# A change to a kernel

A Trainium2 kernel in raw Bass. Each change is traced through the code before it is run; then its result is given, and at the end why.

## The inputs

From the reference program:

~~~python
kernel_name = 'mk_early_fusion_d1_tok_img768_r4_a693d9'
~~~

The reference program's inputs, by name, type and shape:

~~~text
x: float32 [64, 12, 224, 224]
txt: float32 [64, 32, 192]
L0_tok_channel_weights: float32 [12, 192]
L0_attn_norm_scale: float32 [192]
L0_attn_norm_bias: float32 [192]
L0_attn_W_attn: float32 [192, 576]
L0_attn_b_attn: float32 [576]
L0_attn_W_proj: float32 [192, 192]
L0_attn_b_proj: float32 [192]
L0_attn_sinks: float32 [12]
L0_attn_rezero: float32 [1]
L0_ffn_gate_w: float32 [8, 192]
L0_ffn_w13: float32 [8, 1024, 192]
L0_ffn_w2: float32 [8, 192, 512]
L0_ffn_norm_w: float32 [8, 192]
~~~

## The kernel

This version passes the check below. Parts that the changes do not touch are left out, as marked.

~~~python
import math
from contextlib import ExitStack
import numpy as np
import concourse.bass as bass
from concourse import mybir
IMG, PATCH, CH = 224, 16, 12
SIDE = IMG // PATCH
HALF = PATCH // 2
XP = CH * HALF
XF = 2 * IMG
BANDS = ((0, 5), (5, 10), (10, SIDE))
NG = len(BANDS)
D = 192
HEADS, HD = 12, 16
PAIRS = HEADS // 2
TXT = 32
T = SIDE * SIDE + TXT
TT = T // 2
IMG1 = SIDE * SIDE - TT
C = D // 2
C1 = C + 1
E, TOPK, HID = 8, 2, 512
NEG = -1e30
FAR = 1 << 20
RW = 204
COL_W, COL_ID = D, D + E
LN_EPS, RMS_EPS = 1e-5, 1e-6
SUB = 4
ROWS = TT * SUB
def capacity(tokens):
    return int(math.ceil(1.25 * TOPK * tokens / E))
# ... lines 32 to 57 left out
    for par in range(2):
# ... lines 59 to 72 left out
CONST_NAMES = ["cos", "sin", "ident", "mask_q0", "mask_k", "sel", "split", "small",
               "before", "filler"]
class Batch:
    def __init__(self, half, par, lag=0):
        self.par = (par - lag) % 2
        self.half = half + (par - lag) // 2
        self.b = 2 * half + (par - lag)
    def ago(self, n):
        return Batch(self.half, self.par, n)
def wait(eng, sem, value):
    if not (isinstance(value, int) and value <= 0):
        eng.wait_ge(sem, value)
def hold(eng, sem, value, held):
    if not (isinstance(value, int) and value <= 0):
        eng.wait_ge(sem, value)
        eng.sem_inc(held, 1)
def build(nc, x, txt, chan_w, norm_scale, norm_bias, w_attn, b_attn, w_proj, b_proj, sinks,
# ... lines 90 to 92 left out
    ALU, ACT, AX = mybir.AluOpType, mybir.ActivationFunctionType, mybir.AxisListType
    B = x.shape[0]
    TOKENS = B * T
    CAP = capacity(TOKENS)
    SLOTS = E * CAP
    FILLS = CAP // T
    TILES = CAP // ROWS
    assert FILLS * T == CAP and TILES * ROWS == CAP and TILES % 2 == 0 and B % 2 == 0
    assert CAP % (2 * T) == 0
    moe_rows = nc.dram_tensor("moe_rows", [SLOTS + 2 * ROWS, RW], fp32).ap()
    ctx = ExitStack()
    with ctx:
        def sb(name, shape, dt=fp32):
            return ctx.enter_context(nc.sbuf_tensor(name, shape, dt))
        def sem(name):
            return ctx.enter_context(nc.semaphore(name))
        bank = [ctx.enter_context(nc.psum_tensor(f"bank{i}", [128, 512], fp32)) for i in range(8)]
# ... lines 110 to 121 left out
        before = sb("before", [TT, TT], bf16)
# ... lines 123 to 154 left out
        pieces = sb("pieces", [128, 16 * HID + 4 * ROWS], fp32r)
        QF, KF = HEADS * T, PAIRS * 2 * (TT + 1)
        assert 2 * (QF + KF) <= 16 * HID + 4 * ROWS
        q_t = [pieces[:, QF * i:QF * (i + 1)].rearrange("p (a n) -> p a n", a=HEADS) for i in range(2)]
        k_t = [pieces[:, 2 * QF + KF * i:2 * QF + KF * (i + 1)].rearrange("p (a t n) -> p a t n", a=PAIRS, t=2)
               for i in range(2)]
        top = sb("top", [TT, 2, HEADS])
        shift = sb("shift", [TT, 2, 128])
        shift_hi = sb("shift_hi", [128, T], fp32r)
        shift_t = sb("shift_t", [128, T], fp32r)
        prob = sb("prob", [128, HEADS * T])
        staging, start = {}, 0
        for name, rows, width in (("mask_q0", TT, 4 * TT), ("mask_k", TT, 4 * TT), ("sel", 128, HEADS * (TT + 1)),
                                  ("before", TT, TT), ("sink_col", 128, HEADS)):
            staging[name] = prob[0:rows, start:start + width]
            start += width
        prob0 = prob[0:TT + 1, :].rearrange("p (a n) -> p a n", a=HEADS)
        prob1 = sb("prob1", [TT, HEADS, TT])
        y_t = sb("y_t", [128, 3, T])
        rden = sb("rden", [TT, 2, HEADS])
        yn = sb("yn", [TT, 2, 2, C1])
        yn_t = sb("yn_t", [C1, 2, T])
        h2 = [sb(f"h2_{i}", [TT, 2, D]) for i in range(2)]
        st2 = sb("st2", [TT, 2, 6])
        mv2 = sb("mv2", [TT, 2, 2])
        rstd2 = sb("rstd2", [TT, 2])
        scaled2 = sb("scaled2", [TT, 2])
        shifted2 = sb("shifted2", [TT, 2])
        var2 = sb("var2", [TT, 2])
        row = [sb(f"row{i}", [TT, 2, RW]) for i in range(2)]
        xf_t = sb("xf_t", [C, 2, T])
        best = sb("best", [TT, 2, 8])
        best_i = sb("best_i", [TT, 2, 8], u32)
        best_f = bank[7][0:TT, 32:36]
        place = bank[7][0:TT, 48:48 + 2 * E].rearrange("p (t e) -> p t e", t=2)
        gexp = sb("gexp", [TT, 2])
        gden = sb("gden", [TT, 2])
        gw = bank[7][0:TT, 36:40]
        hot = sb("hot", [TT, 2, 2, E])
        counts = [sb(f"counts{i}", [TT, 3, E], bf16) for i in range(2)]
        seen, hot_sum = ([c[:, rows, :] for c in counts] for rows in (0, slice(1, 3)))
        over = sb("over", [TT, 2, E])
        pick = sb("pick", [TT, 2, 2, E])
        wpick = sb("wpick", [TT, 2, 2, E])
        slot_f = sb("slot_f", [TT, 4])
        slot = [sb(f"slot{i}", [TT, 4], u32) for i in range(2)]
        token = sb("token", [TT, 2])
        taken = 0
        def view(parts, a, b):
            nonlocal taken
            taken += a * b
            assert taken <= 2 * SIDE * XF
            return arena[0:parts, taken - a * b:taken].rearrange("p (a b) -> p a b", a=a)
        w_raw = view(128, 2, 2 * HID)
        xr = [view(TT, SUB, RW) for _ in range(2)]
        z = view(TT, SUB, 256)
        act_g = view(128, 2, ROWS)
        hid = view(128, 4, ROWS)
        xw = view(TT, SUB, D)
        ys = [view(TT, SUB, D) for _ in range(2)]
        nw = sb("nw", [128, 2])
# ... lines 216 to 238 left out
        h2_stored = [sem(f"h2_stored{i}") for i in range(2)]
        scattered = [sem(f"scattered{i}") for i in range(2)]
        spare_set = sem("spare_set")
        x_folded = sem("x_folded")
# ... lines 243 to 246 left out
        ln1_step, ln1_done = sem("ln1_step"), sem("ln1_done")
        xn_turned, xn_ready = sem("xn_turned"), sem("xn_ready")
        qk_made = [sem(f"qk_made{t}") for t in range(2)]
        v_made, v_ready = sem("v_made"), sem("v_ready")
        qk_read = [sem(f"qk_read{t}") for t in range(2)]
        qk_rotated = [sem(f"qk_rotated{t}") for t in range(2)]
        qk_high = [sem(f"qk_high{t}") for t in range(2)]
        qk_low = [sem(f"qk_low{t}") for t in range(2)]
        qk_turned = [sem(f"qk_turned{k}") for k in range(6)]
        qk_placed = [sem(f"qk_placed{k}") for k in range(6)]
        scored = [sem(f"scored{k}") for k in range(9)]
        maxed = [sem(f"maxed{k}") for k in range(9)]
        shift_made = sem("shift_made")
        shift_turned, shift_rounded, shift_ready = (sem(n) for n in ("shift_turned", "shift_rounded", "shift_ready"))
        scored_t = [sem(f"scored_t{k}") for k in range(9)]
        probed = [sem(f"probed{k}") for k in range(9)]
        attended = [sem(f"attended{g}") for g in range(3)]
        y_copied = sem("y_copied")
        y_turned = [sem(f"y_turned{t}") for t in range(2)]
        den_ready = sem("den_ready")
        y_normed = sem("y_normed")
        yn_turned, yn_ready = sem("yn_turned"), sem("yn_ready")
        projected, h2_made = sem("projected"), sem("h2_made")
        ln2_step, ln2_done = sem("ln2_step"), sem("ln2_done")
        xf_turned, xf_ready = sem("xf_turned"), sem("xf_ready")
        gated, ranked, gate_exp = (sem(n) for n in ("gated", "ranked", "gate_exp"))
        indexed = sem("indexed")
        hots_summed, ranks_made = sem("hots_summed"), sem("ranks_made")
        route_step = sem("route_step")
        weights_made, row_whole = sem("weights_made"), sem("row_whole")
        seen_counted = sem("seen_counted")
        routed = sem("routed")
        w_loaded = sem("w_loaded")
        w_rounded = sem("w_rounded")
        w_split = sem("w_split")
        rows_loaded = [sem(f"rows_loaded{i}") for i in range(2)]
        squared, rms_sum, rms_made, z_scaled, z_made = (sem(n) for n in ("squared", "rms_sum", "rms_made", "z_scaled", "z_made"))
        za_turned, zb_turned = sem("za_turned"), sem("zb_turned")
        za_rounded, zb_rounded = sem("za_rounded"), sem("zb_rounded")
        za_split, zb_split = sem("za_split"), sem("zb_split")
        gate_up = sem("gate_up")
        silued = sem("silued")
        hid_made, hid_high, hid_low = sem("hid_made"), sem("hid_high"), sem("hid_low")
        down = sem("down")
        numbered, x_weighted, y_weighted = sem("numbered"), sem("x_weighted"), sem("y_weighted")
        added = [sem(f"added{i}") for i in range(2)]
        N_SMALL = 22
        def setup_sync(sp):
            for dst, src in (
                (cos[:, :, :], const["cos"]), (sin[:, :, :], const["sin"]), (ident[:, :], const["ident"]),
                (split[:, :], const["split"]), (small[:, :], const["small"]),
                (filler[:, :, :, :], const["filler"]),
                (scale_col[:, :], norm_scale.rearrange("(c p) -> p c", p=C)),
                (bias_col[:, :], norm_bias.rearrange("(c p) -> p c", p=C)),
                (w_qkv[0:C, :, :], w_attn.rearrange("(c p) n -> p c n", p=C)),
                (b_row, b_attn.rearrange("(a n) -> a n", a=1)),
                (rez[:, :], rezero.rearrange("(a n) -> a n", a=1).to_broadcast([C1, 1])),
                (sink_tok[:, :], sinks.rearrange("(a n) -> a n", a=1).to_broadcast([TT, HEADS])),
                (gate[:, :, :], gate_t.rearrange("(c p) n -> p c n", p=C)),
            ):
                with nc.allow_non_contiguous_dma(reason="columns of a few vectors"):
# ... lines 308 to 332 left out
        def load_image(sp, at):
            wait(sp, x_pooled, NG * (at.b - 1))
            for r in range(HALF):
                sp.dma_start(xin[at.par][CH * r:CH * (r + 1), :, :], x_img[at.b, r, :, :, :]).then_inc(x_loaded[at.par], 16)
        def load_text(sp, at):
            wait(sp, ln1_done, at.b - 1)
            wait(sp, h_kept, at.b - 1)
            sp.dma_start(h[at.par][IMG1:TT, 1, :], txt[at.b, :, :]).then_inc(txt_loaded[at.par], 16)
        def fill_slots(sp, at):
            wait(sp, filled[at.par], 16 * at.half)
            sp.dma_start(rows_e[at.b, :, :, :],
                         filler[:, at.par, :, :].bitcast(fp32).rearrange("p s n -> p (s n)")
                         .unsqueeze(1).to_broadcast([TT, E, 2 * RW])).then_inc(filled[at.par], 16)
        def store_h2(sp, at):
            sp.wait_ge(h2_made, at.b + 1)
            sp.dma_start(out_b[at.b, :, :, :], h2[at.par][:, :, :]).then_inc(h2_stored[at.par], 16)
        def setup_vector(dve):
            n = 0
            def done(ins):
                nonlocal n
                n += 1
                ins.then_inc(step0, 1)
# ... lines 355 to 359 left out
            for tile in (w_qkv[C:C1, :, :], pieces[:, 0:2 * QF].bitcast(fp32), k_t[0][:, :, :, TT:TT + 1].bitcast(fp32), k_t[1][:, :, :, TT:TT + 1].bitcast(fp32),
                         shift[:, :, :], counts[0][:, :, :], counts[1][:, :, :], val[0][:, :, :, :], val[1][:, :, :, :], row[0][:, :, :],
                         row[1][:, :, :]):
                nc.vector.memset(tile, 0.0)
            done(nc.vector.memset(ones[:, :], 1.0))
# ... lines 365 to 399 left out
        def setup_tensor(pe):
            pe.wait_ge(loaded, 16 * N_SMALL)
            for half in range(2):
                for c in range(2):
                    last = nc.tensor.matmul(bank[half][0:1, 0:288], bias_col[:, c:c + 1],
                                            w_qkv[0:C, c, 288 * half:288 * (half + 1)],
                                            start=(c == 0), stop=(c == 1))
            last.then_inc(fold_done, 1)
            pe.wait_ge(prepared, 1)
            pe.wait_ge(bias_placed, 16)
        ROUTE = 9
        RING = [({"S": "score_t", "C": "score", "T": "turn"}[item[0]], int(item[1])) for item in
                "S0 C0 S1 C1 S2 C2 S3 C3 S4 C4 S5 C5 S6 S7 C6 S8 C7 C8 T0 T1 T2 T3 T4 T5".split()]
        TURNS = (0, 3, 1, 4, 2, 5)
        def pool_image(dve, at, g):
            if g == 0:
                wait(dve, h_summed, at.b - 1)
            dve.wait_ge(x_folded, NG * at.b + g + 1)
            lo, hi = BANDS[g]
            ins = nc.vector.tensor_reduce(
                pooled[at.par][:, SIDE * lo:SIDE * hi],
                xin[at.par][:, lo:hi, 0:IMG].rearrange("p i (j c) -> p i j c", c=PATCH), AX.X, ALU.add)
            ins.then_inc(x_pooled, 1)
        norm1 = (st1, mv1, var1, scaled1, rstd1, shifted1, ln1_step, ln1_done)
        norm2 = (st2, mv2, var2, scaled2, rstd2, shifted2, ln2_step, ln2_done)
        def row_stats(dve, at, src, norm):
            stats, mv, _, _, _, _, step, _ = norm
            wait(dve, step, 6 * at.b)
            for t in range(2):
                ins = nc.vector.bn_stats(stats[:, t, :], src[:, t, :])
            ins.then_inc(step, 1)
            hold(dve, step, 6 * at.b + 1, held)
            for t in range(2):
                ins = nc.vector.bn_aggr(mv[:, t, :], stats[:, t, :])
            ins.then_inc(step, 1)
        def norm1_stats(dve, at):
            dve.wait_ge(h_copied, at.b + 1)
            dve.wait_ge(txt_loaded[at.par], 16 * (at.half + 1))
            row_stats(dve, at, h[at.par], norm1)
        def rotate(dve, at, t):
            n = at.b + 1
            dve.wait_ge(qk_made[t], n)
            wait(dve, qk_low[t], at.b)
            src = bank[6][0:TT, 0:2 * D]
            nc.vector.tensor_tensor(rot_c[:, t, :].rearrange("p (a k) -> p a k", k=8), src.rearrange("p (a k) -> p a k", k=8),
                                    cos[:, t, :].unsqueeze(1).to_broadcast([TT, 48, 8]), ALU.mult)
            nc.vector.tensor_tensor(rot_s[:, t, :].rearrange("p (a k) -> p a k", k=16), src.rearrange("p (a k) -> p a k", k=16),
                                    sin[:, t, :].unsqueeze(1).to_broadcast([TT, 24, 16]), ALU.mult).then_inc(qk_read[t], 1)
        def place_q(act, at, r):
            act.wait_ge(qk_turned[r], at.b + 1)
            if r == 0:
                wait(act, scored_t[8], at.b - 1)
            k = TURNS[r]
            src = bank[bank_of("turn", r)]
            for side in range(2):
                lo = slice(64 * side, 64 * side + 64)
                dst = q_t[at.par][lo, :, :].rearrange("p (a s) n -> p a s n", s=2)[:, 2 * k:2 * k + 2, side, :]
                ins = nc.scalar.activation(dst, src[lo, 0:4 * TT].rearrange("p (a n) -> p a n", a=2), ACT.Copy)
            ins.then_inc(qk_placed[r], 1)
        def place_k(dve, at, r):
            dve.wait_ge(qk_turned[r], at.b + 1)
            if r == 1:
                wait(dve, scored_t[8], at.b - 1)
            kk = TURNS[r] - 3
            dst = k_t[at.par][:, 2 * kk:2 * kk + 2, :, 0:TT].rearrange("p a t n -> p (a t) n")
            src = bank[bank_of("turn", r)][:, 0:4 * TT].rearrange("p (a n) -> p a n", a=4)
            nc.vector.tensor_copy(dst, src).then_inc(qk_placed[r], 1)
        def max_scores(dve, at, k):
            n = at.b + 1
            dve.wait_ge(scored[k], n)
            if k == 0:
                wait(dve, shift_made, at.b)
            if k < 3:
                dst, src = top[:, 0, 4 * k:4 * k + 4], bank[bank_of("score", k)][0:TT, 0:4 * TT].rearrange("p (a n) -> p a n", a=4)
            else:
                kk = k - 3
                dst, src = top[:, 1, 2 * kk:2 * kk + 2], bank[bank_of("score", k)][0:TT, 0:2 * T].rearrange("p (a n) -> p a n", a=2)
            nc.vector.tensor_reduce(dst, src, AX.X, ALU.max).then_inc(maxed[k], 1)
        def make_shift(dve, at):
            n = at.b + 1
            dve.wait_ge(maxed[8], n)
            wait(dve, shift_turned, at.b)
            nc.vector.tensor_tensor(shift[:, :, 0:2 * HEADS].rearrange("p t (c a) -> p t c a", c=2),
                                    top[:, :, :].unsqueeze(2).to_broadcast([TT, 2, 2, HEADS]),
                                    sink_top.unsqueeze(1).unsqueeze(1).to_broadcast([TT, 2, 2, HEADS]),
                                    ALU.max).then_inc(shift_made, 1)
        def split_shift(dve, at):
            dve.wait_ge(shift_rounded, at.b + 1)
            wait(dve, scored_t[8], at.b)
            nc.vector.scalar_tensor_tensor(out=shift_t[:, :], in0=shift_hi[:, :].bitcast(fp32), scalar=split[:, 2:3],
                                           in1=bank[7][:, 0:T], op0=ALU.mult, op1=ALU.add).then_inc(shift_ready, 1)
# ... lines 491 to 502 left out
        def residual(dve, at):
            n = at.b + 1
            dve.wait_ge(projected, n)
            dve.wait_ge(h_kept, n)
            wait(dve, ln2_done, at.b - 1)
            wait(dve, h2_stored[at.par], 16 * at.half)
            nc.vector.tensor_tensor(h2[at.par][:, :, :], bank[5][0:TT, 0:2 * D].rearrange("p (t n) -> p t n", t=2),
                                    h_keep[at.par][:, :, :], ALU.add).then_inc(h2_made, 1)
        def norm2_stats(dve, at):
            dve.wait_ge(h2_made, at.b + 1)
            row_stats(dve, at, h2[at.par], norm2)
        def choose(dve, at):
            n = at.b + 1
            hold(dve, gated, n, held)
            for t in range(2):
                ins = nc.vector.max(best[:, t, :], bank[7][0:TT, E * t:E * (t + 1)])
            ins.then_inc(ranked, 1)
            hold(dve, ranked, n, held)
            for t in range(2):
                ins = nc.vector.max_index(best_i[:, t, :], best[:, t, :], bank[7][0:TT, E * t:E * (t + 1)])
            ins.then_inc(indexed, 1)
            dve.wait_ge(indexed, n)
            nc.vector.tensor_copy(best_f.rearrange("p (t k) -> p t k", t=2), best_i[:, :, 0:2]).then_inc(route_step, 1)
            dve.wait_ge(route_step, ROUTE * at.b + 1)
            nc.vector.tensor_tensor(hot[:, :, :, :].rearrange("p t k e -> p (t k) e"),
                                    small[0:TT, E:2 * E].unsqueeze(1).to_broadcast([TT, 4, E]),
                                    best_f.unsqueeze(2).to_broadcast([TT, 4, E]),
                                    ALU.is_equal).then_inc(route_step, 1)
            dve.wait_ge(route_step, ROUTE * at.b + 2)
            wait(dve, seen_counted, at.b)
            with nc.allow_low_precision(reason="whole numbers up to 128"):
                nc.vector.tensor_reduce(hot_sum[at.par], hot[:, :, :, :].rearrange("p t k e -> p t e k"), AX.X, ALU.add).then_inc(hots_summed, 1)
        def weigh(dve, at):
            n = at.b + 1
            first, second = (gw.rearrange("p (t k) -> p t k", t=2)[:, :, i] for i in range(2))
            dve.wait_ge(gate_exp, n)
            dve.wait_ge(ranks_made, n)
            nc.vector.tensor_scalar(gden[:, :], gexp[:, :], 1.0, None, ALU.add).then_inc(route_step, 1)
            dve.wait_ge(route_step, ROUTE * at.b + 7)
            nc.vector.reciprocal(first, gden[:, :]).then_inc(route_step, 1)
            dve.wait_ge(route_step, ROUTE * at.b + 8)
            nc.vector.tensor_tensor(second, gexp[:, :], first, ALU.mult).then_inc(weights_made, 1)
            dve.wait_ge(weights_made, n)
            nc.vector.tensor_tensor(wpick[:, :, :, :].rearrange("p t k e -> p (t k) e"), hot[:, :, :, :].rearrange("p t k e -> p (t k) e"),
                                    gw.unsqueeze(2).to_broadcast([TT, 4, E]), ALU.mult).then_inc(route_step, 1)
            dve.wait_ge(route_step, ROUTE * at.b + 9)
            nc.vector.tensor_reduce(row[at.par][:, :, COL_W:COL_W + E], wpick[:, :, :, :].rearrange("p t k e -> p t e k"), AX.X, ALU.add)
            nc.vector.tensor_copy(row[at.par][:, :, COL_ID:COL_ID + 1].bitcast(u32).rearrange("p a b -> p (a b)"),
                                  token[:, :]).then_inc(row_whole, 1)
            dve.wait_ge(row_whole, n)
            nc.vector.tensor_scalar(token[:, :], token[:, :], float(T), None, ALU.add)
        def assign(dve, at):
            n = at.b + 1
            dve.wait_ge(ranks_made, n)
            ranks = bank[7][0:TT, 0:2 * E].rearrange("p (t e) -> p t e", t=2)
            nc.vector.tensor_scalar(over[:, :, :], ranks, float(CAP), float(FAR), ALU.is_ge, ALU.mult).then_inc(route_step, 1)
            dve.wait_ge(route_step, ROUTE * at.b + 3)
            nc.vector.tensor_tensor(place, ranks, over[:, :, :], ALU.add).then_inc(route_step, 1)
            dve.wait_ge(route_step, ROUTE * at.b + 4)
            nc.vector.tensor_tensor(pick[:, :, :, :], hot[:, :, :, :],
                                    place.unsqueeze(2).to_broadcast([TT, 2, 2, E]), ALU.mult).then_inc(route_step, 1)
            dve.wait_ge(route_step, ROUTE * at.b + 5)
            nc.vector.tensor_reduce(slot_f[:, :], pick[:, :, :, :].rearrange("p t k e -> p (t k) e"), AX.X,
                                    ALU.add).then_inc(route_step, 1)
            dve.wait_ge(route_step, ROUTE * at.b + 6)
            nc.vector.scalar_tensor_tensor(out=slot[at.par][:, :], in0=best_f, scalar=float(CAP), in1=slot_f[:, :],
                                           op0=ALU.mult, op1=ALU.add).then_inc(routed, 1)
            with nc.allow_low_precision(reason="whole numbers up to 128"):
                nc.vector.tensor_reduce(seen[1 - at.par], counts[at.par][:, :, :].rearrange("p r e -> p e r"), AX.X, ALU.add).then_inc(seen_counted, 1)
        def fold_image(pool, at, g):
            pool.wait_ge(x_loaded[at.par], 16 * HALF * (at.half + 1))
            lo, hi = BANDS[g]
            nc.gpsimd.tensor_tensor(xin[at.par][:, lo:hi, 0:IMG], xin[at.par][:, lo:hi, 0:IMG], xin[at.par][:, lo:hi, IMG:XF],
                                    ALU.add).then_inc(x_folded, 1)
        def inverse_std(pool, at, norm):
            _, mv, var, scaled, rstd, shifted, step, done = norm
            mean, spread2 = (mv[:, :, i:i + 1].rearrange("p a b -> p (a b)") for i in range(2))
            pool.wait_ge(step, 6 * at.b + 2)
            wait(pool, done, at.b)
            nc.gpsimd.tensor_tensor(var[:, :], spread2, ln_eps[:, 0:2], ALU.add).then_inc(step, 1)
            pool.wait_ge(step, 6 * at.b + 3)
            nc.gpsimd.tensor_tensor(rstd[:, :], var[:, :], minus_half[:, 0:2], ALU.pow).then_inc(step, 1)
            pool.wait_ge(step, 6 * at.b + 4)
            nc.gpsimd.tensor_tensor(scaled[:, :], mean, rstd[:, :], ALU.mult).then_inc(step, 1)
            pool.wait_ge(step, 6 * at.b + 5)
            nc.gpsimd.tensor_tensor(shifted[:, :], zeros2[:, :], scaled[:, :], ALU.subtract).then_inc(step, 1)
        def add_rotation(pool, at, t):
            pool.wait_ge(qk_read[t], at.b + 1)
            for half in range(2):
                c, sn = (r[:, t, :].rearrange("p (a s k) -> p a s k", s=2, k=8)[:, :, i, :]
                         for r, i in ((rot_c, half), (rot_s, 1 - half)))
                ins = nc.gpsimd.tensor_tensor(c, c, sn, ALU.add)
            ins.then_inc(qk_rotated[t], 1)
        def low_parts(pool, at, t):
            pool.wait_ge(qk_high[t], at.b + 1)
            for hi, lo, of, first in piece_views(t):
                ins = nc.gpsimd.tensor_tensor(lo, of, first.bitcast(fp32), ALU.subtract)
            ins.then_inc(qk_low[t], 1)
        def piece_views(t):
            for side in range(2):
                heads = slice(HEADS * side, HEADS * (side + 1))
                of = rot_c[:, t, D * side:D * (side + 1)].rearrange("p (a k) -> p a k", k=HD)
                of, first = (v.unsqueeze(2).to_broadcast([TT, HEADS, 2, HD]) for v in (of, qk[:, t, heads, 0, :]))
                if side == 0:
                    parts = qk[:, t, heads, :, :].rearrange("p a (c s) k -> p a s c k", s=2)
                else:
                    parts = qk[:, t, heads, :, :].rearrange("p a (s c) k -> p a s c k", s=2)
                yield parts[:, :, 0, :, :], parts[:, :, 1, :, :], of, first
        def high_parts(act, at, t):
            act.wait_ge(qk_rotated[t], at.b + 1)
            wait(act, qk_turned[5], at.b)
            for hi, lo, of, first in piece_views(t):
                ins = nc.scalar.activation(hi, of, ACT.Copy)
            ins.then_inc(qk_high[t], 1)
        def copy_h(act, at):
            n = at.b + 1
            act.wait_ge(h_summed, n)
            wait(act, ln1_done, at.b - 1)
            wait(act, h_kept, at.b - 1)
            nc.scalar.activation(h[at.par][:, 0, :], bank[6][0:TT, 0:D], ACT.Copy)
            nc.scalar.activation(h[at.par][0:IMG1, 1, :], bank[6][0:IMG1, D:2 * D], ACT.Copy).then_inc(h_copied, 1)
        def norm1_apply(act, at):
            act.wait_ge(ln1_step, 6 * (at.b + 1))
            wait(act, xn_turned, at.b)
            for t in range(2):
                ins = nc.scalar.activation(xn[:, t, :, 0:C], h[at.par][:, t, :].rearrange("p (c k) -> p c k", c=2),
                                           ACT.Identity, scale=rstd1[:, t:t + 1], bias=shifted1[:, t:t + 1])
            ins.then_inc(ln1_done, 1)
        def norm2_apply(act, at):
            act.wait_ge(ln2_step, 6 * (at.b + 1))
            wait(act, scattered[at.par], 64 * at.half)
            for t in range(2):
                ins = nc.scalar.activation(row[at.par][:, t, 0:D], h2[at.par][:, t, :], ACT.Identity,
                                           scale=rstd2[:, t:t + 1], bias=shifted2[:, t:t + 1])
            ins.then_inc(ln2_done, 1)
        def keep_h(act, at):
            act.wait_ge(h_copied, at.b + 1)
            act.wait_ge(txt_loaded[at.par], 16 * (at.half + 1))
            wait(act, h2_made, at.b - 1)
            nc.scalar.activation(h_keep[at.par][:, :, :], h[at.par][:, :, :], ACT.Copy).then_inc(h_kept, 1)
        def copy_xn(act, at):
            act.wait_ge(xn_turned, at.b + 1)
            wait(act, v_made, at.b)
            nc.scalar.activation(xn_t[:, :, :], bank[6][0:C1, 0:2 * T].rearrange("p (c n) -> p c n", c=2),
                                 ACT.Copy).then_inc(xn_ready, 1)
        def copy_v(act, at):
            act.wait_ge(v_made, at.b + 1)
            wait(act, attended[2], at.b - 1)
            nc.scalar.activation(val[at.par][0:TT, :, :, 0:HD].rearrange("p t a k -> p (t a) k"),
                                 bank[6][0:TT, 0:2 * D].rearrange("p (a k) -> p a k", k=HD), ACT.Copy).then_inc(v_ready, 1)
        def round_shift(act, at):
            act.wait_ge(shift_turned, at.b + 1)
            wait(act, shift_ready, at.b)
            nc.scalar.activation(shift_hi[:, :], bank[7][:, 0:T], ACT.Copy).then_inc(shift_rounded, 1)
        def exp_scores(act, at, k):
            g, m = divmod(k, 3)
            act.wait_ge(scored_t[k], at.b + 1)
            if m == 0:
                wait(act, attended[g], at.b)
            src = bank[bank_of("score_t", k)]
            if m < 2:
                p = 2 * g + m
                nc.scalar.activation(prob0[:, 2 * p:2 * p + 2, :], src[0:TT + 1, 0:2 * T].rearrange("p (a n) -> p a n", a=2),
                                     ACT.Exp, scale=0.25).then_inc(probed[k], 1)
            else:
                nc.scalar.activation(prob1[:, 4 * g:4 * g + 4, :], src[0:TT, 0:4 * TT].rearrange("p (a n) -> p a n", a=4),
                                     ACT.Exp, scale=0.25).then_inc(probed[k], 1)
        def copy_y(act, at):
            act.wait_ge(attended[2], at.b + 1)
            wait(act, y_turned[1], at.b)
            nc.scalar.activation(y_t[:, 0:2, :], bank[4][:, 0:2 * T].rearrange("p (a n) -> p a n", a=2), ACT.Copy)
            nc.scalar.activation(y_t[:, 2, :], bank[5][:, 0:T], ACT.Copy).then_inc(y_copied, 1)
        def copy_yn(act, at):
            act.wait_ge(yn_turned, at.b + 1)
            wait(act, projected, at.b)
            nc.scalar.activation(yn_t[:, :, :], bank[4][0:C1, 0:2 * T].rearrange("p (c n) -> p c n", c=2),
                                 ACT.Copy).then_inc(yn_ready, 1)
        def copy_xf(act, at):
            act.wait_ge(xf_turned, at.b + 1)
            wait(act, gated, at.b)
            nc.scalar.activation(xf_t[:, :, :], bank[7][0:C, 0:2 * T].rearrange("p (c n) -> p c n", c=2),
                                 ACT.Copy).then_inc(xf_ready, 1)
        def exp_gap(act, at):
            act.wait_ge(ranked, at.b + 1)
            wait(act, weights_made, at.b)
            for t in range(2):
                ins = nc.scalar.activation(gexp[:, t:t + 1], best[:, t, 0:1], ACT.Exp, scale=-1.0, bias=best[:, t, 1:2])
            ins.then_inc(gate_exp, 1)
        def sum_channels(pe, at):
            n = at.b + 1
            pe.wait_ge(x_pooled, NG * n)
            wait(pe, v_ready, at.b)
            for t, (lo, hi) in enumerate(((0, TT), (TT, SIDE * SIDE))):
                ins = nc.tensor.matmul(bank[6][0:hi - lo, D * t:D * (t + 1)], pooled[at.par][:, lo:hi], chan[:, :],
                                       start=True, stop=True)
            ins.then_inc(h_summed, 1)
        def turn_xn(pe, at):
            n = at.b + 1
            pe.wait_ge(ln1_done, n)
            for c in range(2):
                for t in range(2):
                    ins = nc.tensor.transpose(bank[6][0:C1, T * c + TT * t:T * c + TT * (t + 1)], xn[:, t, c, :], ident[0:TT, 0:TT])
            ins.then_inc(xn_turned, 1)
        def make_qk(pe, at, t):
            n = at.b + 1
            pe.wait_ge(xn_ready, n)
            if t == 1:
                pe.wait_ge(qk_read[0], n)
            for c in range(2):
                ins = nc.tensor.matmul(bank[6][0:TT, 0:2 * D], xn_t[:, c, TT * t:TT * (t + 1)], w_qkv[:, c, 0:2 * D],
                                       start=(c == 0), stop=(c == 1))
            ins.then_inc(qk_made[t], 1)
        def make_v(pe, at):
            n = at.b + 1
            pe.wait_ge(qk_read[1], n)
            for t in range(2):
                for c in range(2):
                    ins = nc.tensor.matmul(bank[6][0:TT, D * t:D * (t + 1)], xn_t[:, c, TT * t:TT * (t + 1)],
                                           w_qkv[:, c, 2 * D:3 * D], start=(c == 0), stop=(c == 1))
            ins.then_inc(v_made, 1)
        def bank_of(kind, k):
            return RING.index((kind, k)) % 4
# ... lines 725 to 773 left out
        def turn_shift(pe, at):
            n = at.b + 1
            pe.wait_ge(shift_made, n)
            wait(pe, routed, at.b - 1)
            for t in range(2):
                ins = nc.tensor.transpose(bank[7][:, TT * t:TT * (t + 1)], shift[:, t, :], ident[0:TT, 0:TT])
            ins.then_inc(shift_turned, 1)
# ... lines 781 to 819 left out
        def after(at, n=1):
            return min(at.b + 1 + n, B) if isinstance(at.b, int) else at.b + 1 + n
        def turn_y(pe, at, t):
            n = at.b + 1
            if t == 0:
                pe.wait_ge(y_copied, n)
            for g in range(3):
                ins = nc.tensor.transpose(bank[4 + t][0:TT, 128 * g:128 * (g + 1)], y_t[:, g, TT * t:TT * (t + 1)], ident[:, :])
            ins.then_inc(y_turned[t], 1)
        def turn_yn(pe, at):
            n = at.b + 1
            pe.wait_ge(y_normed, 2 * n)
            for c in range(2):
                for t in range(2):
                    ins = nc.tensor.transpose(bank[4][0:C1, T * c + TT * t:T * c + TT * (t + 1)], yn[:, t, c, :], ident[0:TT, 0:TT])
            ins.then_inc(yn_turned, 1)
        def project(pe, at):
            n = at.b + 1
            pe.wait_ge(yn_ready, n)
            for t in range(2):
                for c in range(2):
                    ins = nc.tensor.matmul(bank[5][0:TT, D * t:D * (t + 1)], yn_t[:, c, TT * t:TT * (t + 1)], w_out[:, c, :],
                                           start=(c == 0), stop=(c == 1))
            ins.then_inc(projected, 1)
        def turn_xf(pe, at):
            n = at.b + 1
            pe.wait_ge(ln2_done, n)
            pe.wait_ge(shift_ready, after(at))
            for c in range(2):
                for t in range(2):
                    ins = nc.tensor.transpose(bank[7][0:C, T * c + TT * t:T * c + TT * (t + 1)], row[at.par][:, t, C * c:C * (c + 1)],
                                              ident[0:TT, 0:TT])
            ins.then_inc(xf_turned, 1)
        def gate_logits(pe, at):
            n = at.b + 1
            pe.wait_ge(xf_ready, n)
            for t in range(2):
                for c in range(2):
                    ins = nc.tensor.matmul(bank[7][0:TT, E * t:E * (t + 1)], xf_t[:, c, TT * t:TT * (t + 1)], gate[:, c, :],
                                           start=(c == 0), stop=(c == 1))
            ins.then_inc(gated, 1)
        def rank(pe, at):
            n = at.b + 1
            pe.wait_ge(hots_summed, n)
            wait(pe, seen_counted, at.b)
            first, second = bank[7][0:TT, 0:E], bank[7][0:TT, E:2 * E]
            nc.tensor.matmul(first, before[:, :], hot_sum[at.par][:, 0, :], start=True, stop=False)
            nc.tensor.matmul(first, ones[:, :], seen[at.par], start=False, stop=True)
            nc.tensor.matmul(second, before[:, :], hot_sum[at.par][:, 1, :], start=True, stop=False)
            nc.tensor.matmul(second, ones[:, :], hot_sum[at.par][:, 0, :], start=False, stop=False)
            nc.tensor.matmul(second, ones[:, :], seen[at.par], start=False, stop=True).then_inc(ranks_made, 1)
        def step_tensor(pe, p, a, m, t, z):
            def ring(items):
                for c, k in items.split():
                    if c == "S" and t:
                        score_t(pe, a, m, t, int(k))
                    elif c == "C" and m:
                        score(pe, a, m, t, int(k))
                    elif c == "T" and a:
                        turn_qk(pe, a, m, t, int(k))
            ring("S0 C0")
# ... lines 881 to 918 left out
            if t:
                turn_yn(pe, t)
        def step_scalar(act, p, a, m, t, z):
            def exps(items):
                for k in items.split():
                    if t:
                        exp_scores(act, t, int(k))
            exps("0")
            if a:
                norm1_apply(act, a)
            exps("1 2")
            if a:
                copy_xn(act, a)
            exps("3")
            if z:
                norm2_apply(act, z)
            exps("4")
            if z:
                copy_xf(act, z)
            if a:
                high_parts(act, a, 0)
            if m:
                keep_h(act, m)
            exps("5")
            if z:
                exp_gap(act, z)
            exps("6")
            if a:
                high_parts(act, a, 1)
            exps("7 8")
            if a:
                place_q(act, a, 0)
            if t:
                copy_y(act, t)
            if m:
                round_shift(act, m)
            if a:
                place_q(act, a, 2)
                copy_v(act, a)
                place_q(act, a, 4)
            if p:
                copy_h(act, p)
            if t:
                copy_yn(act, t)
        def step_vector(dve, p, a, m, t, z):
            def maxima(items):
                for k in items.split():
                    if m:
                        max_scores(dve, m, int(k))
            if a:
                norm1_stats(dve, a)
            maxima("0")
            if z:
                residual(dve, z)
                norm2_stats(dve, z)
            maxima("1 2")
            if p:
                pool_image(dve, p, 0)
            if a:
                rotate(dve, a, 0)
            maxima("3")
# ... lines 980 to 1007 left out
        PEEL = 6
        def batches(half, par, known=None):
            return [Batch(half, par, lag) if known is None or 0 <= known - lag < B else None for lag in range(5)]
        def steps(eng, step):
            def one(half, par, known):
                step(eng, *batches(half, par, 2 * half + par if known else None))
            for i in range(PEEL):
                one(i // 2, i % 2, True)
            with eng.Fori(PEEL // 2, B // 2) as half:
                one(half, 0, False)
                one(half, 1, False)
            for i in range(B, B + 4):
                one(i // 2, i % 2, True)
        def pass1_sync(sp):
            def one(half, par, fill, known=None):
                p, _, _, _, z = batches(half, par, known)
                if known is None or known + 1 < B:
                    load_image(sp, Batch(half, par, -1))
                if z:
                    store_h2(sp, z)
                if p:
                    load_text(sp, p)
                if fill:
                    fill_slots(sp, p)
# ... lines 1032 to 1052 left out
                    fold_image(pool, p, 1)
                if a:
                    add_rotation(pool, a, 0)
                    add_rotation(pool, a, 1)
                    low_parts(pool, a, 0)
                    low_parts(pool, a, 1)
                if p:
                    fold_image(pool, p, 2)
                if gone:
                    scatter_waits(pool, gone, fill)
                if known is not None and known >= B:
                    scatter_waits(pool, z, fill)
            for i in range(PEEL):
                one(i // 2, i % 2, i)
            with pool.Fori(PEEL // 2, FILLS // 2) as half:
                one(half, 0, fill=True)
                one(half, 1, fill=True)
            with pool.Fori(FILLS // 2, B // 2) as half:
                one(half, 0, fill=False)
                one(half, 1, fill=False)
            for i in range(B, B + 4):
                one(i // 2, i % 2, i)
        def scatter_waits(pool, z, fill):
            if fill or (fill is None and z.b < FILLS):
                pool.wait_ge(filled[z.par], 16 * (z.half + 1))
            else:
                pool.wait_ge(filled[z.par], 16 * (FILLS // 2))
            scatter_rows(pool, z)
        def scatter_rows(pool, at):
            pool.wait_ge(row_whole, at.b + 1)
            hold(pool, routed, at.b + 1, held)
            for t in range(2):
                for k in range(TOPK):
                    nc.gpsimd.indirect_dma_start(
                        out=moe_rows[0:SLOTS, :],
                        out_offset=bass.IndirectOffsetOnAxis(ap=slot[at.par][:, 2 * t + k:2 * t + k + 1], axis=0),
                        in_=row[at.par][:, t, :], in_offset=None, bounds_check=SLOTS - 1, oob_is_err=False,
                    ).then_inc(scattered[at.par], 16)
        rows_n = moe_rows.rearrange("(n p s) w -> n p s w", p=TT, s=SUB)
        def load_expert(sp, e, par):
            for dst, src in ((w_raw[:, 0, :], w13_t[e, 0:128, :]), (w_raw[0:64, 1, :], w13_t[e, 128:D, :]),
                             (w_raw[64:128, 1, :], w13_t[e, 128:D, :]),
                             (nw[:, 0:1], norm_w_t[e, 0:128, :]), (nw[0:64, 1:2], norm_w_t[e, 128:D, :]),
                             (nw[64:128, 1:2], norm_w_t[e, 128:D, :]),
                             (w_dn[par][:, :, :], w2_t[e, :, :].rearrange("(j p) n -> p j n", p=128))):
                sp.dma_start(dst, src).then_inc(w_loaded, 16)
        def load_rows(sp, n, par):
            sp.dma_start(xr[par][:, :, :], rows_n[n, :, :, :]).then_inc(rows_loaded[par], 16)
        WP = 6
        def weight_piece(par, i):
            if i < 4:
                c, cols = i // 2, slice(HID * (i % 2), HID * (i % 2 + 1))
                return w_raw[:, c, cols], w_hi[par][:, c, cols], w_lo[par][:, c, cols], nw[:, c:c + 1]
            js = slice(2 * (i - 4), 2 * (i - 4) + 2)
            return w_dn[par][:, js, :], w_dn2[par][:, js, 0, :], w_dn2[par][:, js, 1, :], None
        def round_expert(act, e, par, i):
            if i == 0:
                act.wait_ge(w_loaded, 112 * (e + 1))
                wait(act, down, TILES * (e - 1))
                if isinstance(e, int) and e == 0:
                    act.wait_ge(scored_t[8], B)
            raw, hi, _, scale = weight_piece(par, i)
            if scale is None:
                ins = nc.scalar.activation(hi, raw, ACT.Copy)
            else:
                ins = nc.scalar.activation(hi, raw, ACT.Copy, scale=scale)
            ins.then_inc(w_rounded, 1)
        def split_expert(dve, e, par, i):
            dve.wait_ge(w_rounded, WP * e + i + 1)
            raw, hi, lo, scale = weight_piece(par, i)
            if scale is None:
                ins = nc.vector.tensor_tensor(lo, raw, hi.bitcast(fp32), ALU.subtract)
            else:
                ins = nc.vector.scalar_tensor_tensor(out=lo, in0=raw, scalar=scale, in1=hi.bitcast(fp32), op0=ALU.mult,
                                                     op1=ALU.subtract)
            ins.then_inc(w_split, 1)
        PIECES = ((0, 1), (2, 3), (4,), (5,))
        def pieces_of(late, par, j):
            mine = PIECES[2 * late + par] if late is not None else ()
            return mine[j - 2:j - 1] if j >= 2 else ()
        def square_rows(act, n, par, pair):
            act.wait_ge(rows_loaded[par], 16 * (pair + 1))
            wait(act, rms_sum, n)
            for s in range(SUB):
                ins = nc.scalar.activation(sq[:, s, :], xr[par][:, s, 0:D], ACT.Square, accum_out=ssum[:, s:s + 1])
            ins.then_inc(squared, 1)
        def make_z(dve, n, par):
            dve.wait_ge(rms_made, n + 1)
            wait(dve, zb_turned, n)
            for s in range(SUB):
                ins = nc.vector.tensor_scalar(z[:, s, 0:D], xr[par][:, s, 0:D], rms2[:, s:s + 1], None, ALU.mult)
            ins.then_inc(z_scaled, 1)
            dve.wait_ge(z_scaled, n + 1)
            nc.vector.tensor_copy(z[:, :, D:256], z[:, :, 128:D]).then_inc(z_made, 1)
        def mean_square(dve, n):
            dve.wait_ge(squared, n + 1)
            nc.vector.tensor_scalar(rms[:, :], ssum[:, :], 1.0 / D, RMS_EPS / 4.0, ALU.mult, ALU.add).then_inc(rms_sum, 1)
        def take_numbers(dve, n, par, pair, e):
            wait(dve, added[par], 16 * SUB * pair)
            dve.wait_ge(rows_loaded[par], 16 * (pair + 1))
            hold(dve, y_weighted, n, held)
            nc.vector.tensor_copy(w_slot[par][:, :].unsqueeze(2), xr[par][:, :, bass.ds(COL_W + e, 1)])
            nc.vector.tensor_copy(who[par][:, :].unsqueeze(2),
                                  xr[par][:, :, COL_ID:COL_ID + 1].bitcast(u32)).then_inc(numbered, 1)
        def weigh_x(act, n, par):
            act.wait_ge(numbered, n + 1)
            wait(act, y_weighted, n)
            for s in range(SUB):
                ins = nc.scalar.activation(xw[:, s, :], xr[par][:, s, 0:D], ACT.Copy, scale=w_slot[par][:, s:s + 1])
            ins.then_inc(x_weighted, 1)
        def turn_z(pe, n):
            pe.wait_ge(z_made, n + 1)
            wait(pe, za_split, n)
            wait(pe, zb_split, n)
            for s in range(SUB):
                ins = nc.tensor.transpose(bank[4][:, TT * s:TT * (s + 1)], z[:, s, 0:128], ident[0:TT, 0:TT])
            ins.then_inc(za_turned, 1)
            for s in range(SUB):
                ins = nc.tensor.transpose(bank[5][:, TT * s:TT * (s + 1)], z[:, s, 128:256], ident[0:TT, 0:TT])
            ins.then_inc(zb_turned, 1)
        def round_za(act, n):
            act.wait_ge(za_turned, n + 1)
            nc.scalar.activation(za_hi[:, :], bank[4][:, 0:ROWS], ACT.Copy).then_inc(za_rounded, 1)
        def round_zb(act, n):
            act.wait_ge(zb_turned, n + 1)
            nc.scalar.activation(zb_hi[:, :], bank[5][:, 0:ROWS], ACT.Copy).then_inc(zb_rounded, 1)
        def split_za(dve, n):
            dve.wait_ge(za_rounded, n + 1)
            nc.vector.tensor_tensor(za_lo[:, :], bank[4][:, 0:ROWS], za_hi[:, :].bitcast(fp32), ALU.subtract).then_inc(za_split, 1)
        def split_zb(dve, n):
            dve.wait_ge(zb_rounded, n + 1)
            nc.vector.tensor_copy(zb[0:64, :], zb_hi[0:64, :].bitcast(fp32))
            nc.vector.tensor_tensor(zb[64:128, :], bank[5][64:128, 0:ROWS], zb_hi[64:128, :].bitcast(fp32),
                                    ALU.subtract).then_inc(zb_split, 1)
# ... lines 1187 to 1204 left out
        def silu(act, n, j):
            act.wait_ge(gate_up, 4 * n + j + 1)
            if j >= 2:
                act.wait_ge(hid_made, 4 * n + j - 1)
            else:
                wait(act, hid_made, 4 * n + j - 1)
            nc.scalar.activation(act_g[:, j % 2, :], bank[2 * (j % 2)][:, 0:ROWS], ACT.Silu).then_inc(silued, 1)
        def make_hid(dve, n, j):
            dve.wait_ge(silued, 4 * n + j + 1)
            nc.vector.tensor_tensor(hid[:, j, :], bank[2 * (j % 2) + 1][:, 0:ROWS], act_g[:, j % 2, :], ALU.mult).then_inc(hid_made, 1)
        def high_hid(act, n, j):
            act.wait_ge(hid_made, 4 * n + j + 1)
            if j == 0:
                wait(act, down, n)
            nc.scalar.activation(hid2[:, j, 0, :], hid[:, j, :], ACT.Copy).then_inc(hid_high, 1)
        def low_hid(dve, n, j):
            dve.wait_ge(hid_high, 4 * n + j + 1)
            nc.vector.tensor_tensor(hid2[:, j, 1, :], hid[:, j, :], hid2[:, j, 0, :].bitcast(fp32),
                                    ALU.subtract).then_inc(hid_low, 1)
# ... lines 1224 to 1235 left out
        def weigh_rows(dve, n, par):
            dve.wait_ge(down, n + 1)
            dve.wait_ge(x_weighted, n + 1)
            for s in range(SUB):
                ins = nc.vector.scalar_tensor_tensor(
                    out=ys[par][:, s, :], in0=bank[6 + s // 2][0:TT, D * (s % 2):D * (s % 2 + 1)], scalar=w_slot[par][:, s:s + 1],
                    in1=xw[:, s, :], op0=ALU.mult, op1=ALU.add)
            ins.then_inc(y_weighted, 1)
        def inverse_rms(pool, n):
            pool.wait_ge(rms_sum, n + 1)
            nc.gpsimd.tensor_tensor(rms2[:, :], rms[:, :], minus_half[:, 0:SUB], ALU.pow).then_inc(rms_made, 1)
        def add_rows(pool, n, par, pair, first):
            pool.wait_ge(numbered, n + 1)
            if first:
                wait(pool, added[0], 16 * SUB * pair)
                wait(pool, added[1], 16 * SUB * pair)
            hold(pool, y_weighted, n + 1, held)
            for s in range(SUB):
                nc.gpsimd.indirect_dma_start(
                    out=out[:, :], out_offset=bass.IndirectOffsetOnAxis(ap=who[par][:, s:s + 1], axis=0),
                    in_=ys[par][:, s, :], in_offset=None, bounds_check=TOKENS - 1, oob_is_err=False,
                    compute_op=ALU.add).then_inc(added[par], 16)
        PT = TILES // 2
        def over_tiles(eng, tile, between=None):
            def expert(e, e_par):
                def pair_of(k):
                    pair = e * PT + k
                    first, last = (isinstance(k, int) and k == i for i in (0, PT - 1))
                    late = k - (PT - 2) if isinstance(k, int) and k >= PT - 2 else None
                    for par in range(2):
                        tile(2 * pair + par, e, e_par, par, pair, first, last, late)
# ... lines 1267 to 1278 left out
        def ahead(n, par, pair):
            return n + 1, 1 - par, pair + par
        block = ctx.enter_context(nc.Block())
        @block.sync
        def _(sp):
# ... lines 1284 to 1288 left out
            for par in range(2):
                sp.wait_ge(scattered[par], 64 * (B // 2))
            for par in range(2):
                load_rows(sp, par, par)
            def tile(n, e, e_par, par, pair, first, last, late):
                sp.wait_ge(z_made, n + 1)
                sp.wait_ge(x_weighted, n + 1)
                sp.wait_ge(numbered, n + 1)
                load_rows(sp, n + 2, par)
            def between(e, par):
                hold(sp, w_split, WP * e, held)
                hold(sp, down, TILES * (e - 1), held)
                load_expert(sp, e, par)
# ... lines 1302 to 1311 left out
            def tile(n, e, e_par, par, pair, first, last, late):
                inverse_rms(pool, n + 2)
                add_rows(pool, n, par, pair, first and not par)
# ... lines 1315 to 1331 left out
                def weights(j):
                    for piece in pieces_of(late, par, j):
                        split_expert(dve, e + 1, 1 - e_par, piece)
# ... lines 1335 to 1364 left out
                def weights(j):
                    for piece in pieces_of(late, par, j):
                        round_expert(act, e + 1, 1 - e_par, piece)
# ... lines 1368 to 1388 left out
            def tile(n, e, e_par, par, pair, first, last, late):
                if par == 0:
                    pe.wait_ge(w_split, WP * (e + 1))
                for j in range(4):
                    expert_up(pe, n, e_par, j)
                turn_z(pe, n + 1)
                expert_down(pe, n, e_par)
            over_tiles(pe, tile)
def kernel(**inputs):
    import concourse.bacc as bacc
    from concourse.bass_utils import run_bass_kernel_spmd
    def host(name):
        return np.asarray(inputs[name])
# ... lines 1402 to 1420 left out
    for name, a in list(arrays.items()) + [("const_" + k, v) for k, v in fixed.items()]:
        a = np.ascontiguousarray(a)
        feeds[f"in_{name}"] = a
        aps[name] = nc.dram_tensor(f"in_{name}", a.shape, mybir.dt.from_np(a.dtype), kind="ExternalInput").ap()
    out = nc.dram_tensor("out", [tokens + ROWS, D], mybir.dt.float32, kind="ExternalOutput").ap()
# ... lines 1426 to 1429 left out
~~~

## The check

Each version is built for the chip and then run in the instruction-level simulator with its race detector on. The run must end, and the outputs must be finite and agree with the reference within bounds. A version can fail by a data race, a semaphore race, a deadlock, NaN or inf, wrong values, a read of memory that it has not written, or a refusal by the build. The simulator fills memory that was never written with NaN and refuses most reads of bytes that still belong to an earlier tile.

## Change 1, to the kernel above

~~~diff
--- before.py
+++ after.py
@@ -182,6 +182,7 @@
         shifted2 = sb("shifted2", [TT, 2])
         var2 = sb("var2", [TT, 2])
         row = [sb(f"row{i}", [TT, 2, RW]) for i in range(2)]
+        xf = sb("xf", [TT, 2, D])
         xf_t = sb("xf_t", [C, 2, T])
         best = sb("best", [TT, 2, 8])
         best_i = sb("best_i", [TT, 2, 8], u32)
@@ -274,6 +275,7 @@
         hots_summed, ranks_made = sem("hots_summed"), sem("ranks_made")
         route_step = sem("route_step")
         weights_made, row_whole = sem("weights_made"), sem("row_whole")
+        row_filled = sem("row_filled")
         seen_counted = sem("seen_counted")
         routed = sem("routed")
         w_loaded = sem("w_loaded")
@@ -554,6 +556,7 @@
         def assign(dve, at):
             n = at.b + 1
             dve.wait_ge(ranks_made, n)
+            wait(dve, scattered[at.par], 64 * at.half)
             ranks = bank[7][0:TT, 0:2 * E].rearrange("p (t e) -> p t e", t=2)
             nc.vector.tensor_scalar(over[:, :, :], ranks, float(CAP), float(FAR), ALU.is_ge, ALU.mult).then_inc(route_step, 1)
             dve.wait_ge(route_step, ROUTE * at.b + 3)
@@ -630,11 +633,14 @@
             ins.then_inc(ln1_done, 1)
         def norm2_apply(act, at):
             act.wait_ge(ln2_step, 6 * (at.b + 1))
-            wait(act, scattered[at.par], 64 * at.half)
+            wait(act, xf_turned, at.b)
             for t in range(2):
-                ins = nc.scalar.activation(row[at.par][:, t, 0:D], h2[at.par][:, t, :], ACT.Identity,
+                ins = nc.scalar.activation(xf[:, t, :], h2[at.par][:, t, :], ACT.Identity,
                                            scale=rstd2[:, t:t + 1], bias=shifted2[:, t:t + 1])
             ins.then_inc(ln2_done, 1)
+        def fill_row(act, at):
+            wait(act, scattered[at.par], 64 * at.half)
+            nc.scalar.activation(row[at.par][:, :, 0:D], xf[:, :, :], ACT.Copy).then_inc(row_filled, 1)
         def keep_h(act, at):
             act.wait_ge(h_copied, at.b + 1)
             act.wait_ge(txt_loaded[at.par], 16 * (at.half + 1))
@@ -847,7 +853,7 @@
             pe.wait_ge(shift_ready, after(at))
             for c in range(2):
                 for t in range(2):
-                    ins = nc.tensor.transpose(bank[7][0:C, T * c + TT * t:T * c + TT * (t + 1)], row[at.par][:, t, C * c:C * (c + 1)],
+                    ins = nc.tensor.transpose(bank[7][0:C, T * c + TT * t:T * c + TT * (t + 1)], xf[:, t, C * c:C * (c + 1)],
                                               ident[0:TT, 0:TT])
             ins.then_inc(xf_turned, 1)
         def gate_logits(pe, at):
@@ -946,6 +952,8 @@
             if a:
                 high_parts(act, a, 1)
             exps("7 8")
+            if z:
+                fill_row(act, z)
             if a:
                 place_q(act, a, 0)
             if t:
@@ -1080,6 +1088,7 @@
             scatter_rows(pool, z)
         def scatter_rows(pool, at):
             pool.wait_ge(row_whole, at.b + 1)
+            pool.wait_ge(row_filled, at.b + 1)
             hold(pool, routed, at.b + 1, held)
             for t in range(2):
                 for k in range(TOPK):
~~~

### Trace

1. The diff, in order.
 - New SBUF tensor `xf`, [TT, 2, D] fp32.
 - New semaphore `row_filled`.
 - `assign` (Vector) gains `wait(dve, scattered[at.par], 64 * at.half)`.
 - `norm2_apply` (Scalar) waits `xf_turned` at `at.b` in place of `scattered`, and writes `xf` in place of `row[par][:, :, 0:D]`.
 - New `fill_row` (Scalar): waits `scattered`, copies `xf` to `row[par][:, :, 0:D]`, increments `row_filled`.
 - `turn_xf` (Tensor) reads `xf` instead of `row`.
 - `step_scalar` calls `fill_row(act, z)` after `exps("7 8")`.
 - `scatter_rows` (Pool queue) waits `row_filled` at `at.b + 1`.

2. Shapes and legality. TT = (196 + 32)/2 = 114 and D = 192, so `xf` costs 2·192·4 = 1536 bytes per partition. The transpose input `xf[:, t, C*c:C*(c+1)]` is [114, 96] fp32, as the row slice was, and its output stays `bank[7][0:96, ...]`. `fill_row` reads [114, 2, 192] in SBUF and writes [114, 2, 192] with row pitch 204, both fp32, with Copy. These are ordinary Scalar operands. The SBUF total cannot be formed because several allocations are left out; growth is small. The printed semaphores from `h2_stored` on number about 130, plus some unseen, so one more likely fits.

3. Does `turn_xf` read written bytes? `norm2_apply(b)` writes both t halves and the second increments `ln2_done` to b+1. Tensor has `pe.wait_ge(ln2_done, n)` with n = b+1. All 384 columns are written under the name `xf` by then. Closed.

4. Does `fill_row` see its own engine's write? Both instructions are on Scalar, and `fill_row` has no wait on `ln2_done`. The Trainium skill's Vector page warns that a same-engine read after write needs a semaphore, with a Scalar example. In `step_scalar`, after `norm2_apply(z)` comes `copy_xf(z)`, which has `act.wait_ge(xf_turned, at.b + 1)`. Tensor raises `xf_turned` to b+1 only after passing `ln2_done >= b+1`. So Scalar has, before `fill_row(z)`, waited on a chain that begins with completion of the `xf` writes. For b = 0: `ln2_done` 1, `xf_turned` 1, then `copy_xf`, then `fill_row`. For the last batch, B-1, the calls stand in the same order under `if z`. That chain is the semaphore the warning asks for.

5. `xf` is a single buffer; can `norm2_apply(b+1)` overwrite it too early? Two readers exist.
 - Tensor's `turn_xf(b)`: the new wait `xf_turned >= b+1` for batch b+1 covers it. At batch 0 the value is 0 and the helper skips it.
 - Scalar's own `fill_row(b)`: same step, later than it on Scalar, is `copy_yn(act, t)` with t = b+1. It leads through `yn_ready`, `project` (`projected`), `residual` (`h2_made`), `row_stats` and `inverse_std` to `ln2_step >= 6*(b+2)`, which `norm2_apply(b+1)` awaits. The skill's PSUM page says that Scalar's queue is strict FIFO, so the read precedes `copy_yn` and the rewrite follows its result.
 Neither reader can be overtaken.

6. Who protects `row[par]` columns 0:D from the scatter of batch b-2? Each `scatter_rows` issues 2·2 = 4 DMAs of 16, so 64 per batch of a parity. `fill_row(b)` waits 64·half: b = 0 and 1 give 0, b = 2 gives 64, b = 7 gives 192. Before batch b, exactly b//2 batches of that parity were scattered, and 64·(b//2) is the full count. Since scatter(b) itself needs `row_filled >= b+1`, no newer increment of that parity can stand in for an older one. Full counts are required, as the DMA page asks.

7. The removed wait also protected Vector's writes, by way of `ln2_done`, `xf_turned`, `gated` and so on. What covers them now? `assign` writes `slot[par]`; `weigh` writes `row[par]` columns 192:200 and 200. The new wait in `assign` precedes the `slot` write. Does `assign` precede `weigh` in the left-out part of `step_vector`? `choose` makes 2 increments of `route_step` and `assign` makes 4, so 6; `weigh` adds the seventh, then waits for `ROUTE * at.b + 7`. Starting `weigh` first would leave only 3 at that wait and stop Vector in the passing code. So `assign` comes first, and its wait covers `row` also. For b = 2: `scattered[0] >= 64` before `slot[0]`, then `row[0]`. Scatter(b) needs `routed` b+1, raised after this wait, so the count cannot be met by scatter(b).
 `choose`, which runs before that wait, writes `best`, `best_i`, `best_f`, `hot` and `hot_sum`; no scatter reads those.

8. Is the scattered row whole? The DMA reads all 204 columns. Columns 0:192 come from `fill_row` (`row_filled`), 192:201 from `weigh` (`row_whole`), and 201:204 from the setup memset. Pool waits both counts at b+1 before its first descriptor. Scalar and Vector may now write the same row tensor together, where they were ordered before. Elements: Scalar has 0..191 and 204..395; Vector has 192..200 and 396..404. No byte is shared, and SBUF, unlike PSUM, has no bank conflict on different bytes. The outer extents interleave, but the sets are disjoint.

9. Can the new waits form a cycle? In step s, z = s-4. `fill_row` and `assign` wait for the scatter of batch s-6. In the steady state Pool scatters `gone`, placed by the calls as the batch before z, so s-6 is scattered at the end of its step s-1. That needs `row_filled` from Scalar's step s-2 and Vector's `row_whole` and `routed` of step s-2. All lie earlier. The old code needed the same scatter earlier still, in `norm2_apply` of step s, and `assign` was already downstream of it.
 In the tail, `known >= B`, Pool scatters z in its own step after its rotations and low parts. `fill_row(z)` stands behind `high_parts(a, 1)` and exps 7 and 8 of t. Those need `qk_rotated`, which Pool raised earlier in that step, and Tensor's scores. None needs the scatter. The exact `gone` assignment is left out; nothing printed closes a loop.

10. `norm2_apply`'s new wait adds no hold-up: `copy_xf(b)` on the same engine already waited for `xf_turned >= b+1` in the step before. The h2 rewrite remains guarded by `ln2_done >= b-1` in `residual`, and `ln2_done` still marks the reader of `h2`.

11. Values: Copy of fp32 `xf` into fp32 `row` stores the same numbers, and the router now reads the identical normalised values. Pass two waits for 64·(B//2) scatters per parity, which now include `row_filled`. `xf` is outside the arena, so reuse does not touch it.

12. Weighing. No fault follows from the printed lines. The riskiest new access is Scalar's same-engine read of `xf` in `fill_row`, closed by `act.wait_ge(xf_turned, at.b + 1)` in `copy_xf`; next is Vector's write of `row` and `slot`, closed by the new wait in `assign`. What remains is the unseen SBUF total and the unseen Pool order. The forecast is a pass.

Verdict before the run: it passes the check (chance of passing: 88 in 100).

### Result

The version passed the check. It also gave the right result on a Trainium2 chip.

## Why change 1 passed

A near version failed with a data race:

~~~text
RaceCondition: Single-core race (core 0)
WRITE(slot0) without proper synchronization with prior op READ(slot0) that updates scattered0 to 16, but this WRITE only waited on scattered0 >= 0.
Prior Instruction I-1085 :  PL DMACopy out=[dt.float32@moe_rows_set:[[204, 36480], [1, 204]]] in=[dt.float32@row0_set:[[408, 114], [1, 204]], dt.uint32@slot0_set:[[4, 114], [1, 1]], R[Pool_val_36479_1083]] queue=qPoolDynamic mode=Copy oob_is_err=False cce_op=AluOpType.bypass single_packet=False ant_dge_precooked=False  update:S[scattered0]+=16
[cut]
~~~

From that version to this one:

~~~diff
--- before.py
+++ after.py
@@ -538,5 +538,4 @@
             n = at.b + 1
             first, second = (gw.rearrange("p (t k) -> p t k", t=2)[:, :, i] for i in range(2))
-            wait(dve, scattered[at.par], 64 * at.half)
             dve.wait_ge(gate_exp, n)
             dve.wait_ge(ranks_made, n)
@@ -558,4 +557,5 @@
             n = at.b + 1
             dve.wait_ge(ranks_made, n)
+            wait(dve, scattered[at.par], 64 * at.half)
             ranks = bank[7][0:TT, 0:2 * E].rearrange("p (t e) -> p t e", t=2)
             nc.vector.tensor_scalar(over[:, :, :], ranks, float(CAP), float(FAR), ALU.is_ge, ALU.mult).then_inc(route_step, 1)
~~~

The change takes `wait(act, scattered[at.par], 64 * at.half)` out of `norm2_apply`. Through `ln2_done`, `xf_turned`, `gated` and the ranking, that wait had also ordered Vector's reuse of `row[par]` and `slot[par]` after the scatter of two batches earlier. The new wait in `fill_row` covers Scalar's columns 0:D, but not Vector's write of `slot[par]` in `assign`.

What keeps Vector right is `wait(dve, scattered[at.par], 64 * at.half)` in `assign`, before `slot[at.par]` is written. It also covers `weigh`, which must follow: its `ROUTE * at.b + 7` counts two increments from `choose`, four from `assign` and one of its own.

The near version had this wait at the head of `weigh`, too late for `slot`. Its message reports this: a WRITE of slot0 after the Pool DMA I-1085, which reads slot0 as offsets, where the write "only waited on scattered0 >= 0". That DMA raises scattered0 to 16; likely it is the first of batch 0's four and the write is batch 2's in `assign`. Batch 2 needs 64.

The rule comes from code and message: a buffer that a DMA reads may be rewritten by an engine's compute once that engine is ordered after that DMA's full completion count. The Trainium skill's DMA page supports the full count.

The new same-engine read of `xf` is held by `act.wait_ge(xf_turned, at.b + 1)` in `copy_xf`.

The trace in hindsight. The forecast was right. Step 7 decided it: it saw that the removed wait had also covered Vector's writes, proved from the `route_step` counts that `assign` precedes `weigh`, and placed the new wait before the `slot` write. The near version's race confirms that hazard. Steps 4 and 5 closed the reuse of `xf`. Step 2 left the SBUF total open, and step 9 relied on left-out Pool lines for `gone`; the passing build and run settle both for this program.

To carry over. When a buffer-reuse wait is moved off a shared upstream instruction, list every buffer that the DMA reads, its offset tile included, and check that each engine's first rewrite comes after a wait for the DMA's full count. A wait in a later function of the same engine does not cover the earlier one's write.
